# A change to a kernel

A Trainium2 kernel in raw Bass. Each change is traced through the code before it is run; then its result is given, and at the end why.

## The inputs

The reference program's inputs, by name, type and shape:

~~~text
x: float32 [625, 512]
src: int32 [20000]
dst: int32 [20000]
edge_weight: float32 [20000]
node_vec: float32 [625]
L0_gnn_W0_1: float32 [512, 512]
L0_gnn_W1_1: float32 [512, 512]
L0_gnn_b1: float32 [512]
L0_gnn_W0_2: float32 [512, 512]
L0_gnn_W1_2: float32 [512, 512]
L0_gnn_b2: float32 [512]
L0_mix_Wq: float32 [512, 512]
L0_mix_bq: float32 [512]
L0_mix_Wk: float32 [512, 512]
L0_mix_bk: float32 [512]
L0_mix_Wv: float32 [512, 512]
L0_mix_bv: float32 [512]
L0_mix_Wo: float32 [512, 512]
L0_mix_bo: float32 [512]
L0_mix_temperature: float32 [1]
L0_ffn_w_gate: float32 [1408, 512]
L0_ffn_w_up: float32 [1408, 512]
L0_ffn_w_down: float32 [512, 1408]
L1_gnn_W: float32 [1024, 512]
L1_gnn_b: float32 [512]
L1_mix_Wq: float32 [512, 512]
L1_mix_Wkv: float32 [1024, 512]
L1_ffn_Wg: float32 [512, 8]
L1_ffn_W1: float32 [8, 512, 1024]
L1_ffn_b1: float32 [8, 1024]
L1_ffn_W2: float32 [8, 1024, 512]
L1_ffn_b2: float32 [8, 512]
L2_gnn_W1: float32 [512, 1024]
L2_gnn_att_src1: float32 [4, 256]
L2_gnn_att_dst1: float32 [4, 256]
L2_gnn_b1: float32 [1024]
L2_gnn_W2: float32 [1024, 1024]
L2_gnn_att_src2: float32 [4, 256]
L2_gnn_att_dst2: float32 [4, 256]
L2_gnn_b2: float32 [1024]
L2_gnn_fcW: float32 [1024, 512]
L2_gnn_fcb: float32 [512]
L2_mix_Wq: float32 [512, 512]
L2_mix_Wk: float32 [512, 512]
L2_mix_Wv: float32 [512, 512]
L2_mix_Wo: float32 [512, 512]
L2_mix_omega_q: float32 [64, 64]
L2_mix_omega_k: float32 [64, 64]
L2_ffn_Wr: float32 [15, 512]
L2_ffn_br: float32 [15]
L2_ffn_W1: float32 [16, 512, 2048]
L2_ffn_b1: float32 [16, 2048]
L2_ffn_W2: float32 [16, 2048, 512]
L2_ffn_b2: float32 [16, 512]
L3_gnn_weight: float32 [512, 512]
L3_mix_Wq: float32 [512, 512]
L3_mix_bq: float32 [512]
L3_mix_Wk: float32 [512, 512]
L3_mix_bk: float32 [512]
L3_mix_Wv: float32 [512, 512]
L3_mix_bv: float32 [512]
L3_mix_Wo: float32 [512, 512]
L3_mix_bo: float32 [512]
L3_mix_W1: float32 [512, 128]
L3_mix_b1: float32 [128]
L3_mix_W2: float32 [128, 512]
L3_mix_b2: float32 [512]
L3_mix_g1: float32 [512]
L3_mix_be1: float32 [512]
L3_mix_g2: float32 [512]
L3_mix_be2: float32 [512]
L3_ffn_w_up: float32 [128, 512]
L3_ffn_w_down: float32 [512, 128]
~~~

## The kernel

This version passes the check below. Parts that the changes do not touch are left out, as marked.

~~~python
from contextlib import ExitStack
import numpy as np
import concourse.bass as bass
from concourse import mybir
ALU = mybir.AluOpType
ACT = mybir.ActivationFunctionType
AX = mybir.AxisListType
F32 = mybir.dt.float32
F16 = mybir.dt.float16
BF16 = mybir.dt.bfloat16
I32 = mybir.dt.int32
U32 = mybir.dt.uint32
NODES = 625
ROWS = 125
TILES = NODES // ROWS
# ... lines 16 to 20 left out
EDGES = 20000
EDGE_TILES = EDGES // ROWS
QUAD = 4
EDGE_QUADS = EDGE_TILES // QUAD
BANKS = 8
BANK = 512
HEADS, HDIM = 8, 64
# ... lines 28 to 39 left out
ROUND = 1.5 * 2 ** 23
class Signal:
    def __init__(self, sem):
        self.sem, self.count = sem, 0
# ... lines 44 to 46 left out
    def span(self, raises):
# ... lines 48 to 54 left out
        self.psum = ctx.enter_context(nc.psum_tensor("psum", [128, BANKS, BANK], F32))
# ... lines 56 to 69 left out
def turned(rows, cols, source, ident, at=0):
    return ("turn", rows, at, cols, (source, ident))
def fill(nc, bank, products):
    for kind, rows, at, cols, terms in products:
# ... lines 74 to 82 left out
def rows_of(t):
    return slice(t * ROWS, (t + 1) * ROWS)
def chunk(c):
    return slice(c * 128, (c + 1) * 128)
class Scope:
    made = 0
# ... lines 89 to 93 left out
def signals(nc, ctx, tag):
    held = []
    def signal(name):
        held.append(nc.alloc_semaphore(tag + name))
        return held[-1]
    def clear():
        numbers = sorted(sem.num for sem in held)
        for first in numbers:
            if first - 1 not in numbers:
                end = first
                while end in numbers:
                    end += 1
                nc.gpsimd.sem_clear(range(first, end))
        for sem in held:
# ... lines 108 to 124 left out
class RowNorm:
    def __init__(self, core, sb, signal, ones, src, dst, eps=1e-5):
        self.core, self.src, self.dst, self.eps = core, src, dst, eps
# ... lines 128 to 134 left out
        self.moments_taken, self.roots_taken = signal("moments_taken"), signal("roots_taken")
        self.rows_normed = signal("rows_normed")
    def on_vector(self, dve):
        nc, done, y, q = self.core.nc, self.core.vector_done, self.y[:, :], self.q[:, :]
        def step(last):
            last.then_inc(done.sem, 1)
            dve.wait_ge(done.sem, done.up())
# ... lines 142 to 147 left out
        nc.vector.tensor_scalar(self.ve[:, :], self.mv[:, :, 1], self.eps, None, ALU.add).then_inc(self.moments_taken, 1)
        dve.wait_ge(self.roots_taken, 1)
# ... lines 150 to 157 left out
    def on_scalar(self, act):
        nc = self.core.nc
        nc.scalar.activation(self.unused[:, :], self.ones, ACT.Sqrt)
        act.wait_ge(self.moments_taken, 1)
        nc.scalar.activation(self.root[:, :], self.ve[:, :], ACT.Sqrt).then_inc(self.roots_taken, 1)
class GroupNorm:
    def __init__(self, core, sb, signal, ones, src, dst, groups, eps=1e-5, like=None):
        self.core, self.src, self.dst, self.groups, self.eps, self.ones = core, src, dst, groups, eps, ones
# ... lines 166 to 173 left out
        self.moments_taken, self.roots_taken = signal("moments_taken"), signal("roots_taken")
# ... lines 175 to 177 left out
    def on_vector(self, dve, g, last):
        nc, done, (a, b) = self.core.nc, self.core.vector_done, self.groups[g]
        y, q, ve = self.y[:, a:b], self.q[:, a:b], self.ve[:, a:b]
        def step(last):
            last.then_inc(done.sem, 1)
            dve.wait_ge(done.sem, done.up())
# ... lines 184 to 187 left out
        nc.vector.tensor_scalar(ve, self.mv[:, a:b, 1], self.eps, None, ALU.add).then_inc(self.moments_taken, 1)
        dve.wait_ge(self.roots_taken, g + 1)
# ... lines 190 to 199 left out
    def on_scalar(self, act, g):
        a, b = self.groups[g]
        act.wait_ge(self.moments_taken, g + 1)
        self.core.nc.scalar.activation(self.root[:, a:b], self.ve[:, a:b], ACT.Sqrt).then_inc(self.roots_taken, 1)
class TailNorm:
    def __init__(self, core, sb, signal, src, dst, groups, before=None, eps=1e-5):
        self.core, self.src, self.dst, self.groups, self.eps = core, src, dst, groups, eps
# ... lines 207 to 222 left out
    def on_vector(self, dve, g, last):
        nc, done, (a, b) = self.core.nc, self.core.vector_done, self.groups[g]
        y, q, ve, shift = [v[:, a:b] for v in (self.y, self.q, self.ve, self.shift)]
        def step(last):
            last.then_inc(done.sem, 1)
            dve.wait_ge(done.sem, done.up())
# ... lines 229 to 232 left out
        nc.vector.tensor_scalar(ve, self.mv[:, a:b, 1], self.eps, None, ALU.add).then_inc(self.moments_taken, 1)
        dve.wait_ge(self.moments_taken, self.groups_before + g + 1)
        dve.wait_ge(self.roots_taken, self.groups_before + g + 1)
        step(nc.vector.reciprocal(y, self.root[:, a:b]))
        step(nc.vector.scalar_tensor_tensor(out=q, in0=y, scalar=-0.5, in1=ve, op0=ALU.mult, op1=ALU.mult))
        step(nc.vector.tensor_tensor(q, q, y, ALU.mult))
        step(nc.vector.scalar_tensor_tensor(out=y, in0=q, scalar=1.5, in1=y, op0=ALU.add, op1=ALU.mult))
# ... lines 240 to 243 left out
    def take_roots(self, act, g):
        a, b = self.groups[g]
        act.wait_ge(self.moments_taken, self.groups_before + g + 1)
        self.core.nc.scalar.activation(self.root[:, a:b], self.ve[:, a:b], ACT.Sqrt).then_inc(self.roots_taken, 1)
    def on_scalar(self, act, g, first=0):
        act.wait_ge(self.group_scaled, self.groups_before + g + 1)
        a, b = self.groups[g]
        for t in range(max(a, first), b):
            self.core.nc.scalar.activation(self.dst[:, t, :], self.src[:, t, :], ACT.Identity, bias=self.shift[:, t:t + 1],
                                           scale=self.y[:, t:t + 1]).then_inc(self.rows_normed, 1)
def w_view(w):
    return w.rearrange("(c p) n -> p c n", p=128)
def bcast(v, parts=ROWS):
    return v.rearrange("(a n) -> a n", a=1).to_broadcast([parts, v.shape[0]])
def layer0(core, c, d):
# ... lines 259 to 262 left out
    WIN = 32
    WINDOWS = (NODES + WIN - 1) // WIN
# ... lines 265 to 267 left out
    with ExitStack() as ctx:
# ... lines 269 to 278 left out
        temp = sb("temp", [ROWS, 1])
        signal = signals(nc, ctx, "a0_")
# ... lines 281 to 288 stand in the diff
            "gate_landed2", "up_landed0", "up_landed1", "up_landed2", "sized", "compared", "signed", "ternary", "quantised",
            "x_cut", "x_split", "multiplied", "factors_landed"]}
        sem.update({n: core.by_pool[n].sem for n in ("staged0", "staged1", "shares_stored", "down_landed")})
        share_landed = [signal(f"share_landed{j}") for j in range(9)]
        used = [signal(f"one_hots_used{b}") for b in range(QUAD)]
        made = [signal(f"one_hots_made{b}") for b in range(QUAD)]
        with ExitStack() as early:
            sb1 = Scope(nc, early, "a0e_")
# ... lines 297 to 305 stand in the diff
            mod1 = sb1("mod1", [ROWS, EDGE_TILES], BF16)
            piece = sb1("piece", [ROWS, 3, EDGE_TILES], BF16)
            node_i = sb1("node_i", [ROWS, 640], I32)
            node = sb1("node", [ROWS, 640], F16)
            first32 = sb1("first32", [ROWS, WIN], BF16)
# ... lines 311 to 321 stand in the diff
            mv = sb1("mv", [ROWS, TILES, 2])
            ve = sb1("ve", [ROWS, TILES])
            root = sb1("root", [ROWS, TILES])
            y = sb1("y", [ROWS, TILES])
            q = sb1("q", [ROWS, TILES])
# ... lines 327 to 334 stand in the diff
            def staged(n):
                i, t, w, a, b = parts[n]
# ... lines 337 to 339 left out
            LOADS = 2 * WINDOWS
            def load_step(engine, steps, n):
# ... lines 342 to 354 stand in the diff
                    nc.gpsimd.memset(c.ones[:, :], 1.0)
                    nc.gpsimd.memset(c.below[:, :], 0.0)
# ... lines 357 to 363 left out
                    nc.gpsimd.iota(node_i[:, :], [[1, 640]], base=1, channel_multiplier=0)
                    nc.gpsimd.iota(start_i[:, :], [[1, 1]], base=0, channel_multiplier=WIN)
                    nc.gpsimd.memset(zero[:, :], 0.0).then_inc(sem["constants_made"], 1)
# ... lines 367 to 389 left out
                    for k in range(WINDOWS):
# ... lines 391 to 395 left out
                def _(pe):
# ... lines 397 to 401 left out
                    def project(k, t):
                        if t == 0:
# ... lines 404 to 417 stand in the diff
                        pe.wait_ge(sem["normed"], t + 1)
                        for_act(("turn", t), [turned(128, ROWS, c.xn[:, t, chunk(m)], c.ident[0:ROWS, 0:ROWS], at=128 * m)
                                              for m in range(CH)])
                    for t in range(TILES):
                        pe.wait_ge(sem["scalar_freed"], for_scalar.nth(("turn", t)))
                        project("q", t)
                        if t == 0:
# ... lines 425 to 431 stand in the diff
                                             start=True, stop=True).then_inc(sem["spread_filled"], 1)
                        if t >= 2:
                            pe.wait_ge(sem["steps_known"], 1)
                            for n in range(5 * (t - 2), 5 * (t - 1)):
                                load_step(pe, steps, n)
                    for t in range(TILES):
                        project("k", t)
                        for n in range(5 * (t + 3), 5 * (t + 4)):
                            load_step(pe, steps, n)
# ... lines 441 to 469 stand in the diff
                        n = for_scalar.meet(name)
                        act.wait_ge(sem["scalar_filled"], n + 1)
                        return for_scalar.bank(n)
# ... lines 473 to 485 stand in the diff
                        act.wait_ge(sem[f"staged{n % 2}"], 16 * (n // 2 + 1))
                        for g in range(w * (b - a) // 128):
# ... lines 488 to 491 left out
                    act.wait_ge(sem["constants_made"], 1)
                    nc.scalar.activation(warm[:, :], c.ones[0:ROWS, 0:1], ACT.Sqrt)
# ... lines 494 to 502 stand in the diff
                    nc.scalar.activation(col[:, 0, :], cols_i[:, 0, :], ACT.Copy, bias=1.0)
                    act.wait_ge(sem["dst_landed"], 16)
                    nc.scalar.activation(col[:, 1, :], cols_i[:, 1, :], ACT.Copy)
                    act.wait_ge(sem["rows_landed"], 16)
                    nc.scalar.activation(quad[:, :], quad_i[:, :], ACT.Copy).then_inc(sem["iotas_cast"], 1)
# ... lines 508 to 511 left out
                    for t in range(TILES):
                        project("q", t)
                    for t in range(TILES):
                        project("k", t)
                    for k in range(WINDOWS):
                        if k < len(between) and between[k]:
                            if between[k] == ("h", 0):
# ... lines 519 to 532 stand in the diff
                    done = core.vector_done
                    def step(last):
                        last.then_inc(done.sem, 1)
                        dve.wait_ge(done.sem, done.up())
# ... lines 537 to 544 left out
                    nc.vector.tensor_scalar(ve[:, :], mv[:, :, 1], LN_EPS, None, ALU.add).then_inc(sem["moments_taken"], 1)
                    dve.wait_ge(sem["roots_taken"], 1)
                    step(nc.vector.reciprocal(y[:, :], root[:, :]))
                    step(nc.vector.tensor_tensor(q[:, :], y[:, :], y[:, :], ALU.mult))
                    dve.wait_ge(sem["moments_taken"], 1)
                    step(nc.vector.tensor_tensor(q[:, :], q[:, :], ve[:, :], ALU.mult))
                    step(nc.vector.tensor_scalar(q[:, :], q[:, :], -0.5, 1.5, ALU.mult, ALU.add))
                    step(nc.vector.tensor_tensor(y[:, :], y[:, :], q[:, :], ALU.mult))
                    for t in range(TILES):
# ... lines 554 to 584 stand in the diff
                    nc.vector.tensor_copy(piece[:, 0, :], rest[:, 0, :])
                    step(nc.vector.tensor_scalar(col[:, 2, :], col[:, 1, :], 1.0 / WIN, -(WIN / 2 - 0.5) / WIN, ALU.mult,
                                                 ALU.add))
                    nc.vector.tensor_tensor(rest[:, 1, :], rest[:, 0, :], piece[:, 0, :], ALU.subtract)
                    step(nc.vector.tensor_scalar(col[:, 3, :], col[:, 2, :], ROUND, None, ALU.add))
                    nc.vector.tensor_copy(piece[:, 1, :], rest[:, 1, :])
                    step(nc.vector.tensor_scalar(col[:, 2, :], col[:, 3, :], ROUND, None, ALU.subtract))
                    nc.vector.tensor_tensor(rest[:, 2, :], rest[:, 1, :], piece[:, 1, :], ALU.subtract)
                    step(nc.vector.scalar_tensor_tensor(out=col[:, 3, :], in0=col[:, 2, :], scalar=-float(WIN),
# ... lines 594 to 596 left out
                    table = tables[:, :, :].rearrange("p t (a n) -> p t a n", a=4)
                    nc.vector.tensor_tensor(table[:, :, 0, :],
                                            first32[:, :].unsqueeze(1).to_broadcast([ROWS, EDGE_TILES, WIN]),
                                            mod1[:, :].unsqueeze(2).to_broadcast([ROWS, EDGE_TILES, WIN]),
                                            ALU.is_equal).then_inc(sem["targets_made"], 1)
                    steps = ([], [])
                    dve.wait_ge(sem["steps_known"], 1)
# ... lines 604 to 606 left out
                    for a in range(3):
                        last = nc.vector.tensor_tensor(table[:, :, 1 + a, :], table[:, :, 0, :],
                                                       piece[:, a, :].unsqueeze(2).to_broadcast([ROWS, EDGE_TILES, WIN]),
# ... lines 610 to 612 left out
                    for k in range(WINDOWS):
# ... lines 614 to 616 left out
                                load_step(dve, steps, n)
                        last = nc.vector.scalar_tensor_tensor(out=key[:, k, :], in0=col[:, 2, :], scalar=float(k),
# ... lines 619 to 641 stand in the diff
                        sync.dma_start(dst, src).then_inc(sem[name], 16)
                    for i, (t0, t1) in enumerate(X_PARTS):
# ... lines 644 to 647 left out
                    get(quad_i[:, :], d["dst_rows"].rearrange("(r n) -> r n", n=QUAD * ROWS), "rows_landed")
# ... lines 649 to 665 left out
        bias = sb2("bias", [ROWS, 5, DIM])
# ... lines 667 to 698 left out
        def share_slot(n):
            i, k, a, b = pieces[n]
            slot, of = (n % 5, early_slots) if n < EARLY else ((n - EARLY) % 4, late_slots)
            use = n // 5 if n < EARLY else (n - EARLY) // 4
            return of[slot][:, 0:b - a], share_landed[slot if n < EARLY else 5 + slot], 16 * (use + 1)
        def wait_for_weight(engine, n):
            i, k, a, b = pieces[n]
            engine.wait_ge(sem[("gate_landed", "up_landed")[i] + str(a // BANK) if i < 2 else "down_landed"], 16)
# ... lines 707 to 712 left out
        before = len(for_scalar.names)
        for_scalar, for_vector = Turns([core.bank(j) for j in range(4)]), Turns([core.bank(4 + j) for j in range(4)])
        with nc.Block() as block:
# ... lines 716 to 830 left out
            def _(act):
# ... lines 832 to 835 left out
                def keep_h1(m, half):
                    a, b = HALVES[half]
                    nc.scalar.activation(h1T[:, m, a:b], take(("h1", m, a))[:, 0:b - a], ACT.Relu,
                                         bias=b1[:, m:m + 1]).then_inc(sem["scalar_freed"], 1)
# ... lines 840 to 891 left out
                def begin_up(f):
                    for j, (a, b) in enumerate(HALVES):
# ... lines 894 to 897 left out
                        nc.scalar.activation(acc[:, j, 0:b - a], bank[:, 0:b - a], ACT.Copy,
                                             scale=factors[:, f:f + 1]).then_inc(sem["scalar_freed"], 1)
# ... lines 900 to 932 left out
            def _(dve):
                done = core.vector_done
                def step(last):
                    last.then_inc(done.sem, 1)
                    dve.wait_ge(done.sem, done.up())
# ... lines 938 to 990 left out
                nc.vector.tensor_tensor(
                    by_head(qk[:, :, :]), by_head(qkv[:, 2, :, :]),
                    s["f"][:, :].unsqueeze(2).to_broadcast([ROWS, TH, HDIM]), ALU.mult).then_inc(sem["weighed"], 1)
# ... lines 994 to 1049 left out
                def finish_up(f):
                    for j, (a, b) in enumerate(HALVES):
                        sums = acc[:, j, 0:b - a]
                        dve.wait_ge(sem["scalar_freed"], before + for_scalar.nth(("up", f, a, 0)))
                        for k in range(1, CH):
                            nc.vector.scalar_tensor_tensor(
                                out=sums, in0=take(("up", f, a, k))[:, 0:b - a], scalar=factors[:, k * FT + f:k * FT + f + 1],
                                in1=sums, op0=ALU.mult, op1=ALU.add).then_inc(sem["vector_freed"], 1)
# ... lines 1058 to 1077 left out
            def _(sync):
                for i, name in enumerate(["mix_bq", "mix_bk", "mix_bv", "mix_bo", "gnn_b2"]):
                    for lo, hi in ROW_PARTS:
                        sync.dma_start(bias[lo:hi, i, :], bcast(d["L0_" + name], hi - lo)).then_inc(sem["bias_landed"], 16)
# ... lines 1082 to 1113 left out
def layer1_attention(core, c, d, ahead):
    nc = core.nc
    EPS = 1e-6
    with ExitStack() as ctx:
# ... lines 1118 to 1135 left out
        sem = {n: signal(n) for n in [
            "scalar_filled", "scalar_freed", "vector_filled", "vector_freed", "cleared", "wk_landed", "wv_landed",
            "wq_landed", "w_landed", "b_landed", "low_made", "exponents_done", "mapped", "kv_made", "divided",
            "weights_saved", "gate_landed", "gat_landed", "att1_landed", "att2_landed", "att_folded"]}
# ... lines 1140 to 1144 left out
        with nc.Block() as block:
# ... lines 1146 to 1251 left out
            def _(dve):
                done = core.vector_done
                def step(last):
                    last.then_inc(done.sem, 1)
                    dve.wait_ge(done.sem, done.up())
# ... lines 1257 to 1281 left out
                def add_out(t):
                    for j in range(2):
# ... lines 1284 to 1288 left out
                        nc.vector.tensor_tensor(part, view[:, :, 0:128].rearrange("p a (i e) -> p a i e", i=2),
                                                r.unsqueeze(3).to_broadcast([ROWS, 2, 2, HDIM]), ALU.mult).then_inc(
# ... lines 1291 to 1296 left out
                def fold_attention(halves_of_chunks):
                    for _ in range(halves_of_chunks):
# ... lines 1299 to 1307 left out
                        weights = stage[:, k, :] if layer else ahead.W1[:, k, :]
# ... lines 1309 to 1368 left out
            def _(sync):
# ... lines 1370 to 1385 left out
                for lo, hi in ROW_PARTS:
                    sync.dma_start(c.saved_AT[lo:hi], c.AT[lo:hi, :, :]).then_inc(sem["weights_saved"], 16)
# ... lines 1388 to 1391 left out
def layer1_ffn(core, c, d, ahead):
    nc = core.nc
    FT = FF1 // 128
    with ExitStack() as ctx:
# ... lines 1396 to 1400 left out
        S = sb("S", [ROWS, TILES, EXP1])
# ... lines 1402 to 1407 left out
        at = sb("at", [ROWS, TILES, EXP1])
# ... lines 1409 to 1427 left out
        sem = {n: signal(n) for n in [
            "scalar_filled", "scalar_freed", "vector_filled", "vector_freed", "place_made", "less_max", "exponents_done",
            "shares_known", "ranked", "chosen", "b1_landed", "b2_landed", "w1_landed0", "w1_landed1",
            "w2_landed0", "w2_landed1", "rows_stored", "rows_got0", "rows_got1", "rows_added", "loops_added",
            "xn_stored", "picked", "indexed", "rows_in0", "rows_in1"]}
# ... lines 1433 to 1435 left out
        with nc.Block() as block:
# ... lines 1437 to 1559 left out
            def _(act):
# ... lines 1561 to 1582 left out
                def keep_hidden(e):
                    for f in range(FT):
                        nc.scalar.activation(hT[:, f, :], take(("hidden", e, f))[:, 0:TOP1], ACT.Gelu,
                                             bias=b1[:, e, f:f + 1]).then_inc(sem["scalar_freed"], 1)
# ... lines 1587 to 1592 left out
                def keep_masks(t):
                    for s0 in (0, 4):
                        n = min(4, TILES - s0)
                        nc.scalar.activation(
                            masked[:, t, s0 * ROWS:(s0 + n) * ROWS].rearrange("p (t n) -> p t n", n=ROWS),
                            take(("mask", t, s0))[0:ROWS, :].rearrange("p (t n) -> p t n", n=128)[:, 0:n, 0:ROWS],
                            ACT.Relu, scale=-1e30, bias=peak[0:ROWS, :]).then_inc(sem["scalar_freed"], 1)
# ... lines 1600 to 1615 left out
                nc.scalar.activation(S[:, :, :], S[:, :, :], ACT.Exp).then_inc(sem["exponents_done"], 1)
# ... lines 1617 to 1648 left out
            def _(dve):
                done = core.vector_done
                def step(last):
                    last.then_inc(done.sem, 1)
                    dve.wait_ge(done.sem, done.up())
# ... lines 1654 to 1659 left out
                def order(e):
# ... lines 1661 to 1684 left out
                    weights = nc.vector.scalar_tensor_tensor(out=gate[:, :, e], in0=rank[:, 0, :, e], scalar=float(TOP1),
# ... lines 1686 to 1699 left out
                def number(e):
# ... lines 1701 to 1703 left out
                    nc.vector.tensor_scalar(found[:, e % 2, :, 1], got_numbers[:, :, 1], float(ROWS), None, ALU.mult).then_inc(
# ... lines 1705 to 1734 left out
                nc.vector.tensor_tensor(S[:, :, :], S[:, :, :], wide(row), ALU.subtract).then_inc(sem["less_max"], 1)
# ... lines 1736 to 1825 left out
def layer2_attention(core, c, d, ahead):
# ... lines 1827 to 1829 left out
    with ExitStack() as ctx:
# ... lines 1831 to 1833 left out
        bias, bf = arena[0:ROWS, 14756:15780], arena[0:ROWS, 15780:16292]
# ... lines 1835 to 1845 left out
        both = sb("both", [128, 128])
# ... lines 1847 to 1874 left out
        sem = {n: signal(n) for n in [
            "cleared", "scalar_filled", "scalar_freed", "vector_filled", "vector_freed",
            "scored", "tops_taken", "shifts_made", "low_added", "higher_taken", "exponents_done", "weighted",
            "features_made", "kv_made", "heads_divided", "bias1_landed", "bf_landed", "bias_added", "wq_landed",
            "wk_landed", "omega_landed", "wv_landed", "wo_landed", "w20_landed", "w21_landed", "bias2_landed",
            "fc_landed", "weights_back", "rows_filled", "routes_landed"]}
        norm = GroupNorm(core, sb, signal, c.ones[0:ROWS, 0:1], c.x, c.xn, [(0, TILES - 1), (TILES - 1, TILES)])
        for_scalar, for_vector = Turns([core.bank(j) for j in range(4)]), Turns([core.bank(4 + j) for j in range(4)])
        with nc.Block() as block:
# ... lines 1884 to 1904 left out
            def _(pe):
# ... lines 1906 to 1917 left out
                def used(name):
# ... lines 1919 to 1940 left out
                def project(L, j, t):
                    if L:
                        terms = [(outT[:, k, rows_of(t)], W2[j][:, k, :]) for k in range(2 * CH)]
                    else:
                        terms = [(c.xnT[:, k, rows_of(t)], W1[:, k, j * DIM:(j + 1) * DIM]) for k in range(CH)]
                    for_act(("h", L, j, t), [product(ROWS, terms, DIM)])
# ... lines 1947 to 1956 left out
                def shifts(L, hd):
# ... lines 1958 to 2104 left out
            def _(act):
# ... lines 2106 to 2126 left out
                def shifts(L, hd):
# ... lines 2128 to 2135 left out
                    for s in range(TILES):
                        last = nc.scalar.activation(u[:, hd % 2, s, :], lowB, ACT.Identity,
                                                    bias=a_low[:, s, hd:hd + 1])
# ... lines 2139 to 2147 left out
                def query(k, m, a0, b0):
                    bank = take((k, m, a0))
                    nc.scalar.activation(T[k][:, m, a0:b0], bank[:, 0:b0 - a0], ACT.Copy, scale=HDIM ** -0.5)
                    nc.scalar.activation(sq[:, m, a0:b0], bank[:, 0:b0 - a0], ACT.Square,
                                         scale=HDIM ** -0.5).then_inc(sem["scalar_freed"], 1)
                def features(k):
                    for m in range(CH):
                        for a0, b0 in HALVES:
                            nc.scalar.activation(T[k][:, m, a0:b0], take(("project", k, m, a0))[:, 0:b0 - a0],
                                                 ACT.Exp).then_inc(sem["scalar_freed"], 1)
                            nc.scalar.activation(sq[:, m, a0:b0], take(("norm", k, m, a0))[:, 0:b0 - a0], ACT.Exp,
                                                 scale=-0.5).then_inc(sem["scalar_freed"], 1)
# ... lines 2160 to 2242 left out
                def step(last):
                    last.then_inc(done.sem, 1)
                    dve.wait_ge(done.sem, done.up())
# ... lines 2246 to 2436 left out
def layer2_ffn(core, c, d, ahead):
# ... lines 2438 to 2443 left out
    LIST = 64
# ... lines 2445 to 2450 left out
    with ExitStack() as local:
        sb = Scope(nc, local, "e2_")
        spare, used = ahead.W1[:, :, :].rearrange("p c n -> p (c n)"), []
# ... lines 2454 to 2489 left out
        with ExitStack() as inner:
# ... lines 2491 to 2496 left out
            V = sb2("V", [COLS, 5])
# ... lines 2498 to 2601 left out
                        sync.wait_ge(sem["summed"], end)
# ... lines 2603 to 2703 left out
                        last.then_inc(sem["summed"], 1)
# ... lines 2705 to 2723 left out
                    nc.tensor.matmul(small[0:ROWS, 464:464 + EXP2], col("shift")[0:EXP2, :].to_broadcast([EXP2, ROWS]),
                                     c.ident[0:EXP2, 0:EXP2], start=True, stop=True).then_inc(sem["spread"], 1)
# ... lines 2726 to 2862 left out
                        act.wait_ge(sem["summed"], s + 1)
# ... lines 2864 to 2901 left out
                    def step(last):
                        last.then_inc(done.sem, 1)
                        dve.wait_ge(done.sem, done.up())
# ... lines 2905 to 3257 left out
def layer3(core, c, d, out):
# ... lines 3259 to 3265 left out
    with ExitStack() as ctx:
# ... lines 3267 to 3280 left out
        V = sb("V", [ROWS, TILES, DIM])
# ... lines 3282 to 3294 left out
        scale = sb("scale", [128, 2])
# ... lines 3296 to 3310 left out
        sem = {n: signal(n) for n in [
            "scalar_filled", "scalar_freed", "vector_filled", "vector_freed", "cleared", "wq_landed", "wk_landed",
            "wv_landed", "wo_landed", "wg_landed", "gains_landed", "bv_landed", "late_landed", "ffn_landed", "sized",
            "widened", "inverse_made", "flows_kept", "clipped", "exponents_done", "sink_made", "source_made",
            "queries_scaled", "keys_scaled", "kv_made", "attended", "rows_rounded", "hidden_rounded", "tile_done",
            "stored", "gains_folded"]}
# ... lines 3317 to 3577 left out
                def step(last):
                    last.then_inc(done.sem, 1)
                    dve.wait_ge(done.sem, done.up())
# ... lines 3581 to 3679 left out
                step(nc.vector.tensor_tensor(b1[:, :], b1[:, :], take("shift")[:, 0:1], ALU.add))
# ... lines 3681 to 3705 left out
                        nc.vector.tensor_tensor(c.x[:, t, :], c.x[:, t, :], take(("last", t))[0:ROWS, :],
                                                ALU.add).then_inc(sem["vector_freed"], 1)
# ... lines 3708 to 3785 left out
                sync.wait_ge(sem["stored"], 16 * TILES * len(ROW_PARTS))
# ... lines 3787 to 3808 left out
        core = Core(nc, ctx)
# ... lines 3810 to 3814 left out
        c.AT = sb("weights_from_to", [ROWS, TILES, NODES])
        c.CT = sb("edges_from_to", [ROWS, TILES, NODES])
        c.ident = sb("ident", [128, 128])
# ... lines 3818 to 3892 left out
~~~

## The check

Each version is built for the chip and then run in the instruction-level simulator with its race detector on. The run must end, and the outputs must be finite and agree with the reference within bounds. A version can fail by a data race, a semaphore race, a deadlock, NaN or inf, wrong values, a read of memory that it has not written, or a refusal by the build. The simulator fills memory that was never written with NaN and refuses most reads of bytes that still belong to an earlier tile. The race detector takes semaphore waits and drains, with what follows from them, as order. Queue order serves between TensorE's matmuls and transposes, except in the row-tile case below; on another engine it does not order a compute instruction's write after an earlier compute instruction's read, whatever the distance. It also counts as data races, when nothing orders them, two engines on one PSUM bank and 32-partition quadrant, reads included; two matmuls from different row tiles of one tiling mode into one bank and quadrant; and two Pool instructions in which different Q7 cores both read or both write the same 16 partitions, the cores being counted from each operand's start partition. A wait on an engine's compute instruction covers its earlier compute instructions. Most reads of SBUF or PSUM bytes last written under another tensor's name are refused, padding included.

## Change 1, to the kernel above

~~~diff
--- before.py
+++ after.py
@@ -281,8 +281,8 @@
         sem = {n: signal(n) for n in [
             "constants_made", "x_landed0", "x_landed1", "src_landed", "dst_landed", "rows_landed", "weight_landed", "node_landed",
             "targets_made", "wq_landed", "wk_landed", "wv_landed", "w11_landed", "w01_landed", "w12_landed", "wo_landed", "w02_landed",
-            "moments_taken", "roots_taken", "normed", "selector_made", "iotas_cast", "least_taken", "spread_filled",
-            "spans_known", "steps_known", "tables_made", "scalar_filled", "scalar_freed", "summed", "copied", "turned", "stored",
+            "moments_taken", "roots_taken", "normed", "iotas_cast", "least_taken", "spread_filled",
+            "spans_known", "steps_known", "tables_made", "scalar_filled", "scalar_freed", "summed", "added", "stored",
             "scaled", "biased", "squashed", "flows_known", "exponents_done", "weighed", "scaled_h", "bias_landed", "vector_filled",
             "vector_freed", "small_landed",
             "stage_read", "shares_known", "gate_landed0", "gate_landed1",
@@ -297,9 +297,7 @@
             tables = sb1("tables", [ROWS, EDGE_TILES, 4 * WIN], BF16)
             key = sb1("key", [ROWS, WINDOWS, EDGE_TILES])
             ring = sb1("ring", [ROWS, QUAD, 640], BF16)
-            sel = sb1("sel", [128, 2 * WIN])
             warm = sb1("warm", [ROWS, 1])
-            S = sb1("S", [128, 2, NODES])
             cols_i = sb1("cols_i", [ROWS, 2, EDGE_TILES], I32)
             col = sb1("col", [ROWS, 4, EDGE_TILES])
             rest = sb1("rest", [ROWS, 3, EDGE_TILES])
@@ -311,11 +309,11 @@
             zero = sb1("zero", [ROWS, BANK], BF16)
             quad_i = sb1("quad_i", [EDGE_QUADS, QUAD * ROWS], I32)
             quad = sb1("quad", [EDGE_QUADS, QUAD * ROWS])
-            least = sb1("least", [EDGE_QUADS, 2])
+            least = sb1("least", [EDGE_QUADS, 2 * QUAD])
             start_i = sb1("start_i", [WINDOWS, 1], I32)
             start = sb1("start", [WINDOWS, 2])
-            order = sb1("order", [WINDOWS, 2, EDGE_QUADS])
-            inside = sb1("inside", [WINDOWS, 2, EDGE_QUADS])
+            order = sb1("order", [WINDOWS, 2, EDGE_TILES])
+            inside = sb1("inside", [WINDOWS, 2, EDGE_TILES])
             span = sb1("span", [WINDOWS, 2])
             step_i = sb1("step_i", [WINDOWS, 2], I32)
             stats = sb1("stats", [ROWS, TILES, 6])
@@ -327,8 +325,9 @@
             for_scalar = Turns([core.bank(5), core.bank(6), core.bank(7)])
             sums = [core.psum[:, 0:2, :].rearrange("p b n -> p (b n)"), core.psum[:, 2:4, :].rearrange("p b n -> p (b n)")]
             turns = core.bank(4)
-            tables_of = tables[:, :, :].rearrange("p (q b) n -> p q (b n)", b=QUAD)
-            between = [("v", t) for t in range(TILES)] + [None] * (2 * TILES) + [("h", t) for t in range(TILES)]
+            STARTS = EDGE_TILES - QUAD + 1
+            tables_of = [tables[:, b:b + STARTS, :] for b in range(QUAD)]
+            between = [("v", t) for t in range(TILES)] + [None] * (2 * TILES) + [("h", t) for t in range(TILES - 1)]
             natural = [d[f"L0_ffn_w_{k}_rows"].rearrange("(p t) n -> p t n", p=128) for k in ("gate", "up", "down")]
             parts = [(i, t, 2 if t + 2 <= FT else 1, 0, DIM) for i in range(2) for t in range(0, FT, 2)]
             parts += [(2, t, 1, a, b) for t in range(CH) for a, b in ((0, 768), (768, FFN0))]
@@ -342,13 +341,18 @@
                 ends, shifts = steps
                 k = n % WINDOWS
                 if n < WINDOWS:
-                    ends.append(engine.value_load(step_i[k:k + 1, 1:2], min_val=k + 2, max_val=EDGE_QUADS * (k + 1) + 1))
+                    ends.append(engine.value_load(step_i[k:k + 1, 1:2], min_val=QUAD * (k + 1) + 1,
+                                                  max_val=EDGE_TILES * (k + 1) + 1))
                 else:
-                    shifts.append(engine.value_load(step_i[k:k + 1, 0:1], min_val=-EDGE_QUADS * WINDOWS - 1,
-                                                    max_val=EDGE_QUADS))
-            def quad_at(n, shift):
-                return nc.s_assert_within(n + shift, 0, EDGE_QUADS - 1,
-                                          skip_runtime_bounds_check_because="the quads of a window end within EDGE_QUADS")
+                    shifts.append(engine.value_load(step_i[k:k + 1, 0:1], min_val=-EDGE_TILES * WINDOWS - 1,
+                                                    max_val=EDGE_TILES))
+            def tile_at(n, shift):
+                return nc.s_assert_within(n + shift, 0, STARTS - 1,
+                                          skip_runtime_bounds_check_because="the tiles of a window end within EDGE_TILES")
+            def window_sums(k):
+                return sums[k % 2][0:ROWS, 0:TILES * 4 * WIN].rearrange("p (s a n) -> p s a n", s=TILES, a=4)
+            def window_nodes(k):
+                return slice(k * WIN, min((k + 1) * WIN, NODES))
             with nc.Block() as block:
                 @block.gpsimd
                 def _(gp):
@@ -404,14 +408,13 @@
                             pe.wait_ge(sem[landed[k]], 16)
                         for_act((k, t), [product(ROWS, [(c.xnT[:, m, rows_of(t)], W[slot[k]][:, m, :])
                                                         for m in range(CH)], DIM)])
-                    def turn_window(k):
-                        pe.wait_ge(sem["copied"], k + 1)
-                        if k:
-                            pe.wait_ge(sem["stored"], k)
-                        for s in range(TILES):
-                            last = nc.tensor.matmul(turns[0:ROWS, 64 * s:64 * s + 2 * WIN], S[:, k % 2, rows_of(s)],
-                                                    sel[:, :], start=True, stop=True)
-                        last.then_inc(sem["turned"], 1)
+                    def begin_window(k):
+                        if k >= 2:
+                            pe.wait_ge(sem["added"], k - 1)
+                        nc.tensor.matmul(sums[k % 2][0:ROWS, 0:512], zero[:, 0:ROWS], zero[:, :],
+                                         start=True, stop=False, skip_group_check=True)
+                        nc.tensor.matmul(sums[k % 2][0:ROWS, 512:640], zero[:, 0:ROWS], zero[:, 0:128],
+                                         start=True, stop=False, skip_group_check=True)
                     steps = ([], [])
                     pe.wait_ge(sem["constants_made"], 1)
                     for t in range(TILES):
@@ -425,7 +428,7 @@
                             pe.wait_ge(sem["least_taken"], 1)
                             fill(nc, turns, [turned(WINDOWS, EDGE_QUADS, least[:, i:i + 1].to_broadcast([EDGE_QUADS, WINDOWS]),
                                                     c.ident[0:EDGE_QUADS, 0:EDGE_QUADS], at=i * EDGE_QUADS)
-                                             for i in range(2)]).then_inc(sem["spread_filled"], 1)
+                                             for i in range(2 * QUAD)]).then_inc(sem["spread_filled"], 1)
                         if t == 1:
                             pe.wait_ge(sem["spans_known"], 1)
                             nc.tensor.matmul(turns[0:WINDOWS, 0:1], c.above[0:WINDOWS, 0:WINDOWS], span[:, 1:2],
@@ -441,29 +444,22 @@
                     ends, shifts = steps
                     pe.wait_ge(sem["tables_made"], 1)
                     for k in range(WINDOWS):
-                        if k >= 2:
-                            pe.wait_ge(sem["copied"], k - 1)
-                        nc.tensor.matmul(sums[k % 2][:, 0:512], zero[:, 0:128], zero[:, :],
-                                         start=True, stop=False, skip_group_check=True)
-                        nc.tensor.matmul(sums[k % 2][:, 512:NODES], zero[:, 0:128], zero[:, 0:NODES - 512],
-                                         start=True, stop=False, skip_group_check=True)
+                        begin_window(k)
                         if k < len(between) and between[k]:
                             project(*between[k])
-                        with pe.Fori(ends[k - 1] if k else 1, ends[k], 1) as n:
-                            quad_no = quad_at(n, shifts[k])
+                        with pe.Fori(ends[k - 1] if k else 1, ends[k], QUAD) as n:
+                            tile = tile_at(n, shifts[k])
                             for b in range(QUAD):
-                                weights = tables_of[:, bass.ds(quad_no, 1), 128 * b:128 * (b + 1)].rearrange(
-                                    "p a n -> p (a n)")
+                                targets = tables_of[b][:, bass.ds(tile, 1), :].rearrange("p a n -> p (a n)")
                                 pe.wait_ge(made[b], n)
-                                nc.tensor.matmul(sums[k % 2][:, 0:512], weights, ring[:, b, 0:512],
-                                                 start=False, stop=False, skip_group_check=True)
-                                nc.tensor.matmul(sums[k % 2][:, 512:NODES], weights, ring[:, b, 512:NODES],
-                                                 start=False, stop=False, skip_group_check=True).then_inc(used[b], 1)
-                        nc.tensor.matmul(sums[k % 2][:, 512:NODES], zero[:, 0:128], zero[:, 0:NODES - 512],
+                                for s in range(TILES):
+                                    last = nc.tensor.matmul(sums[k % 2][0:ROWS, 128 * s:128 * (s + 1)],
+                                                            ring[:, b, rows_of(s)], targets,
+                                                            start=False, stop=False, skip_group_check=True)
+                                last.then_inc(used[b], QUAD)
+                        nc.tensor.matmul(sums[k % 2][0:ROWS, 512:640], zero[:, 0:ROWS], zero[:, 0:128],
                                          start=False, stop=True, skip_group_check=True).then_inc(sem["summed"], 1)
-                        if k:
-                            turn_window(k - 1)
-                    turn_window(WINDOWS - 1)
+                    project("h", TILES - 1)
                 @block.scalar
                 def _(act):
                     def take(name):
@@ -473,13 +469,6 @@
                     def project(k, t):
                         dst = hw[:, t, :] if k == "h" else qkv[:, "qkv".index(k), t, :]
                         nc.scalar.activation(dst, take((k, t))[0:ROWS, :], ACT.Copy).then_inc(sem["scalar_freed"], 1)
-                    def store_window(k):
-                        n = min(WIN, NODES - k * WIN)
-                        act.wait_ge(sem["turned"], k + 1)
-                        block5 = turns[0:ROWS, 0:64 * TILES].rearrange("p (s n) -> p s n", n=64)
-                        nc.scalar.activation(c.CT[:, :, k * WIN:k * WIN + n], block5[:, :, 0:n], ACT.Copy)
-                        nc.scalar.activation(c.AT[:, :, k * WIN:k * WIN + n], block5[:, :, WIN:WIN + n],
-                                             ACT.Copy).then_inc(sem["stored"], 1)
                     def sum_group(n):
                         i, t, w, a, b = parts[n]
                         groups = staged(n).rearrange("p (g e) -> p g e", e=128)
@@ -494,9 +483,10 @@
                     nc.scalar.activation(node[:, :], node_i[:, :], ACT.Copy)
                     nc.scalar.activation(first32[:, :], node_i[:, 0:WIN], ACT.Copy)
                     nc.scalar.activation(start[:, 0:1], start_i[:, :], ACT.Copy)
-                    nc.scalar.activation(order[:, 0, :], node_i[0:WINDOWS, 0:EDGE_QUADS], ACT.Copy, bias=float(EDGE_QUADS + 1),
-                                         scale=-1.0)
-                    nc.scalar.activation(order[:, 1, :], node_i[0:WINDOWS, 0:EDGE_QUADS], ACT.Copy)
+                    ranks = node_i[0:WINDOWS, 0:EDGE_TILES].rearrange("p (q b) -> p b q", b=QUAD)
+                    nc.scalar.activation(order[:, 0, :].rearrange("p (b q) -> p b q", b=QUAD), ranks, ACT.Copy,
+                                         bias=float(EDGE_TILES + 1), scale=-1.0)
+                    nc.scalar.activation(order[:, 1, :].rearrange("p (b q) -> p b q", b=QUAD), ranks, ACT.Copy)
                     act.wait_ge(sem["moments_taken"], 1)
                     nc.scalar.activation(root[:, :], ve[:, :], ACT.Sqrt).then_inc(sem["roots_taken"], 1)
                     act.wait_ge(sem["src_landed"], 16)
@@ -519,14 +509,12 @@
                                 act.wait_ge(sem["shares_known"], 1)
                             project(*between[k])
                         act.wait_ge(sem["summed"], k + 1)
-                        if k >= 2:
-                            act.wait_ge(sem["turned"], k - 1)
-                        nc.scalar.activation(S[:, k % 2, :], sums[k % 2][:, 0:NODES], ACT.Copy).then_inc(sem["copied"], 1)
-                        if k:
-                            store_window(k - 1)
+                        at = window_nodes(k)
+                        nc.scalar.activation(c.CT[:, :, at], window_sums(k)[:, :, 0, 0:at.stop - at.start],
+                                             ACT.Copy).then_inc(sem["stored"], 1)
                         for n in range(2 * k, min(2 * k + 2, len(parts))):
                             sum_group(n)
-                    store_window(WINDOWS - 1)
+                    project("h", TILES - 1)
                     act.wait_ge(sem["stored"], WINDOWS)
                 @block.vector
                 def _(dve):
@@ -554,31 +542,33 @@
                         nc.vector.tensor_scalar(c.xn[:, t, :], c.x[:, t, :], mv[:, t, 0:1], y[:, t:t + 1],
                                                 ALU.subtract, ALU.mult).then_inc(sem["normed"], 1)
                     dve.wait_ge(sem["iotas_cast"], 1)
-                    nc.vector.tensor_reduce(least[:, 0:1], quad[:, :], AX.X, ALU.min)
-                    nc.vector.tensor_reduce(least[:, 1:2], quad[:, :], AX.X, ALU.max).then_inc(sem["least_taken"], 1)
+                    by_tile = quad[:, :].rearrange("q (b e) -> q b e", b=QUAD)
+                    nc.vector.tensor_reduce(least[:, 0:QUAD], by_tile, AX.X, ALU.min)
+                    nc.vector.tensor_reduce(least[:, QUAD:2 * QUAD], by_tile, AX.X, ALU.max).then_inc(sem["least_taken"], 1)
                     dve.wait_ge(sem["spread_filled"], 1)
                     nc.vector.tensor_scalar(start[:, 1:2], start[:, 0:1], float(WIN), None, ALU.add).then_inc(done.sem, 1)
                     dve.wait_ge(done.sem, done.up())
-                    step(nc.vector.tensor_scalar(inside[:, 0, :], turns[0:WINDOWS, 0:EDGE_QUADS], start[:, 1:2], None,
+                    step(nc.vector.tensor_scalar(inside[:, 0, :], turns[0:WINDOWS, 0:EDGE_TILES], start[:, 1:2], None,
                                                  ALU.is_lt))
-                    step(nc.vector.scalar_tensor_tensor(out=inside[:, 1, :], in0=turns[0:WINDOWS, EDGE_QUADS:2 * EDGE_QUADS],
+                    step(nc.vector.scalar_tensor_tensor(out=inside[:, 1, :], in0=turns[0:WINDOWS, EDGE_TILES:2 * EDGE_TILES],
                                                         scalar=start[:, 0:1], in1=inside[:, 0, :], op0=ALU.is_ge,
                                                         op1=ALU.mult))
                     step(nc.vector.tensor_tensor(order[:, :, :], order[:, :, :],
-                                                 inside[:, 1, :].unsqueeze(1).to_broadcast([WINDOWS, 2, EDGE_QUADS]),
+                                                 inside[:, 1, :].unsqueeze(1).to_broadcast([WINDOWS, 2, EDGE_TILES]),
                                                  ALU.mult))
                     step(nc.vector.tensor_reduce(span[:, :], order[:, :, :], AX.X, ALU.max))
-                    step(nc.vector.tensor_scalar(span[:, 0:1], span[:, 0:1], -1.0, float(EDGE_QUADS), ALU.mult, ALU.add))
-                    step(nc.vector.tensor_scalar(span[:, 0:1], span[:, 0:1], float(EDGE_QUADS - 1), None, ALU.min))
-                    step(nc.vector.scalar_tensor_tensor(out=span[:, 1:2], in0=span[:, 0:1], scalar=1.0, in1=span[:, 1:2],
-                                                        op0=ALU.add, op1=ALU.max))
-                    nc.vector.tensor_tensor(span[:, 1:2], span[:, 1:2], span[:, 0:1], ALU.subtract).then_inc(
-                        sem["spans_known"], 1)
+                    step(nc.vector.scalar_tensor_tensor(out=span[:, 1:2], in0=span[:, 1:2], scalar=-float(EDGE_TILES),
+                                                        in1=span[:, 0:1], op0=ALU.add, op1=ALU.add))
+                    step(nc.vector.tensor_scalar(span[:, 1:2], span[:, 1:2], 1.0, 1.5, ALU.max, ALU.add))
+                    step(nc.vector.tensor_scalar(span[:, 1:2], span[:, 1:2], 1.0 / QUAD, ROUND, ALU.mult, ALU.add))
+                    nc.vector.tensor_scalar(span[:, 1:2], span[:, 1:2], -ROUND, float(QUAD), ALU.add,
+                                            ALU.mult).then_inc(sem["spans_known"], 1)
                     dve.wait_ge(sem["spans_known"], 1)
+                    step(nc.vector.tensor_tensor(span[:, 0:1], span[:, 0:1], span[:, 1:2], ALU.max))
                     dve.wait_ge(sem["spread_filled"], 2)
-                    nc.vector.tensor_tensor(start[:, 0:1], span[:, 0:1], turns[0:WINDOWS, 0:1], ALU.subtract)
+                    nc.vector.tensor_tensor(start[:, 0:1], span[:, 0:1], turns[0:WINDOWS, 0:1], ALU.add)
                     step(nc.vector.tensor_tensor(start[:, 1:2], span[:, 1:2], turns[0:WINDOWS, 0:1], ALU.add))
-                    nc.vector.tensor_scalar(step_i[:, 0:1], start[:, 0:1], -1.0, None, ALU.add)
+                    nc.vector.tensor_scalar(step_i[:, 0:1], start[:, 0:1], -1.0, float(EDGE_TILES - 1), ALU.mult, ALU.add)
                     nc.vector.tensor_scalar(step_i[:, 1:2], start[:, 1:2], 1.0, None, ALU.add).then_inc(
                         sem["steps_known"], 1)
                     dve.wait_ge(sem["weight_landed"], 16)
@@ -619,23 +609,27 @@
                                                               in1=col[:, 0, :], op0=ALU.is_equal, op1=ALU.mult)
                     step(last)
                     dve.wait_ge(sem["constants_made"], 1)
-                    nc.vector.tensor_copy(sel[:, 0:WIN], c.ident[:, 0:WIN])
-                    step(nc.vector.tensor_tensor(sel[:, WIN:2 * WIN], c.ident[:, WIN:2 * WIN], c.ident[:, 2 * WIN:3 * WIN],
-                                                 ALU.add))
-                    step(nc.vector.tensor_tensor(sel[:, WIN:2 * WIN], sel[:, WIN:2 * WIN], c.ident[:, 3 * WIN:4 * WIN],
-                                                 ALU.add))
                     nc.vector.engine_nop().then_inc(sem["tables_made"], 1)
                     ends, shifts = steps
+                    def add_pieces(k):
+                        at = window_nodes(k)
+                        dve.wait_ge(sem["stored"], k + 1)
+                        nc.vector.tensor_reduce(c.AT[:, :, at],
+                                                window_sums(k)[:, :, 1:4, 0:at.stop - at.start].rearrange("p s a n -> p s n a"),
+                                                AX.X, ALU.add).then_inc(sem["added"], 1)
                     for b in range(QUAD):
                         dve.sem_inc(used[b], 1)
-                    keys_of = key[:, :, :].rearrange("p k (q b) -> p k q b", b=QUAD)
                     for k in range(WINDOWS):
-                        with dve.Fori(ends[k - 1] if k else 1, ends[k], 1) as n:
-                            quad_no = quad_at(n, shifts[k])
+                        with dve.Fori(ends[k - 1] if k else 1, ends[k], QUAD) as n:
+                            tile = tile_at(n, shifts[k])
                             for b in range(QUAD):
                                 dve.wait_ge(used[b], n)
-                                nc.vector.tensor_scalar(ring[:, b, :], node[:, :], keys_of[:, k, bass.ds(quad_no, 1), b],
-                                                        None, ALU.is_equal).then_inc(made[b], 1)
+                                nc.vector.tensor_scalar(ring[:, b, :], node[:, :], key[:, k, b:b + STARTS][:, bass.ds(tile, 1)],
+                                                        None, ALU.is_equal).then_inc(made[b], QUAD)
+                        if k:
+                            add_pieces(k - 1)
+                    add_pieces(WINDOWS - 1)
+                    dve.wait_ge(sem["added"], WINDOWS)
                 @block.sync
                 def _(sync):
                     def get(dst, src, name):
~~~

### Trace

1. The hunks in order.
- Semaphores: `selector_made`, `copied` and `turned` go, `added` comes.
- Buffers: `sel` and `S` go. `least` becomes [40, 8]; `order` and `inside` become [20, 2, 160].
- `STARTS` = 157, `tables_of[b]` are shifted views, and `between` loses ("h", 4), leaving 19 entries.
- `load_step` bounds are now in tiles. `tile_at`, `window_sums` and `window_nodes` are new.
- PE: `begin_window` waits on `added`; the spread has 8 turns in bank 4. The window loop steps by 4, takes `ring` as stationary and writes 5 blocks of 128 columns. `project("h", 4)` comes last.
- ACT: `store_window` goes, `order` is written permuted, and CT is copied straight from `sums`.
- DVE: per-tile min and max, new span arithmetic, `add_pieces`, and `made` is raised by 4.

2. Shapes and banks. WINDOWS = 656 // 32 = 20. `sums[0]` is banks 0-1 and `sums[1]` is banks 2-3. The matmul for s writes columns 128s..128s+128: s = 0..3 fall in the first bank and s = 4 in the second, so none crosses a bank. The stationary `ring[:, b, rows_of(s)]` is [125, 125] bf16 and the moving `targets` is [125, 128] bf16, so K = 125 on both. The spread takes 8 × 40 = 320 columns of bank 4, within 512. Each DVE instruction printed has at most one PSUM tensor input, and the PSUM reads are fp32.

3. Accumulation bits. The Trainium skill, "PSUM — Partial Sum Buffer", states that a starting matmul clears the bits of its whole bank on the quadrants written. `begin_window` has one `start=True` per bank, 125 partitions covering four quadrants, columns 0:512 and 512:640. Every later matmul adds onto those zeros. `project` writes banks 5-7. All 640 columns read by `window_sums` are written on partitions 0..124.

4. Layout of `order`. Turn i lands at column 40i. Columns 0:160 hold minima at (b, q) for tile 4q+b, and columns 160:320 hold maxima. `ranks` reads `node_i` (values 1..160) as "p (q b) -> p b q", so position (b, q) holds 4q+b+1. That equals tile + 1 and matches the layout. `order[:, 0]` = 161 − (tile+1) = 160 − tile.

5. Span arithmetic, with first tile f and last tile l. span0 = 160 − f and span1 = l + 1.
- Count c = span1 − 160 + span0 = l − f + 1, then max(c, 1) + 1.5, divided by 4 and rounded.
- c=1: 0.625→1. c=4: 1.375→1. c=5: 1.625→2. c=8: 2.375→2. c=160: 40.375→40. No tie occurs, so len = 4·ceil(c/4).
- An empty window gives −160, then 1, then len 4.
- span0 = max(160 − f, len). With P the sum of earlier lengths (from `c.above`, whose making is left out), shift = 159 − span0 − P and end = P + len + 1.
- First trip n = P + 1, so tile = 160 − span0 = min(f, 160 − len).
- Last trip: tile = start + len − 4 ≤ 156 = STARTS − 1, and tile + 3 ≤ 159.
- Coverage: start + len − 1 is at least l in both cases. Extra tiles have key 0, and `node` starts at 1, so their one-hots are zero.
- Bounds: end ≥ 4(k+1)+1 holds; shift ≤ 155 and ≥ −1 − 3040, within −3201.

6. Is the write `span[:, 0:1] = max(...)` ordered? PE reads only `span[:, 1:2]`, which DVE only reads from then on. `dve.wait_ge(sem["spans_known"], 1)` orders it after the last write and after the earlier read of span0. The write to `start[:, 0:1]` without a `step` is covered by the following `step`. Earlier readers of `start` were stepped. DVE's reads of bank 4 precede `spans_known`, which PE awaits before the prefix matmul.

7. Ring semaphores.
- `used[b]` starts at 1 and `made[b]` at 0.
- n=1: DVE passes `used ≥ 1` and makes made = 4. PE needs made ≥ 1, passes, and makes used = 5.
- n=5: DVE needs used ≥ 5, met exactly by PE's last matmul of trip 1, and made = 8. PE needs made ≥ 5, which 4 does not meet and 8 does.
- Trip j has n = 4j+1. PE's wait is met only by increment j+1, made = 4j+4. Increment j+2 needs used ≥ 4j+5, which comes after PE's wait.
- Each wait has one possible satisfier, although PE's threshold lies between 4j and 4j+4. The Trainium skill does not say that such a threshold is refused.
- n is continuous over windows, since each length is a multiple of 4.

8. Window handshake.
- PE: `summed` → ACT copy → `stored` → DVE `add_pieces` → `added` → PE `begin_window(k+2)`.
- ACT and DVE on one bank: `dve.wait_ge(sem["stored"], k + 1)` separates them.
- PE rewriting `sums[k % 2]`: `added ≥ k − 1` means `add_pieces(k − 2)` is done, and that follows ACT's copy k − 2.
- While DVE reads window k−1, PE writes window k in the other two banks. ACT's copy k is on those other banks too.
- ACT copy k against DVE's read k−2 on the same banks: `summed` k+1 follows `begin_window(k)`, which follows `added` k−1.
- The closing matmul's increment covers the earlier matmuls in PE order.

9. Can the handshake deadlock?
- DVE finishes loop k, then waits for `stored` k, which needs `summed` k from window k−1. PE has finished that window.
- PE's `begin_window(k+1)` needs `added` k from that same `add_pieces(k−1)`. DVE's last trip of loop k needs only PE's previous trip.
- DVE's first trip of window k+1 needs PE's last trip of k, which waits on nothing later.
- ACT at k does `project` before its `summed` wait, in PE's order.
- k=19: both engines skip `between`, and both do ("h", 4) after the loop, in the same order.
- ACT's `shares_known` wait at k=15 has its producer left out; its position is unchanged.

10. Removed waits. `copied` and `turned` guarded `S` and `turns`, which the loop no longer touches. PE's `stored` wait guarded bank 4 only. The two `step`s on `sel` go, but `step(last)` still stands before the `tables_made` increment. No printed line uses `selector_made`.

11. Ends and values.
- Last window: nodes 608..625, 17 columns, and both readers slice 0:17.
- CT[r, s, node] = Σ ring[e, 125s + r] · table0[e, n], the same orientation that the old turn produced.
- AT is the fp32 sum of pieces 1..3 over the innermost axis, which `sel` summed before.
- `dve.wait_ge(sem["added"], 20)` closes DVE's work.
- ACT's last `project` writes `hw[:, 4, :]` and raises `scalar_freed` after the final `stored` increment, so the closing `stored` wait does not cover it. Its reader and the next block's first waits are left out. `finish_up` counts `scalar_freed` from `before`, a total the move does not change.
- SBUF shrinks, since `S` (5000 bytes) goes and `order` and `inside` add 1920.

12. Weighing. No printed line shows a fault. The riskiest new access is the DVE reduce out of `sums[k % 2]` next to ACT's copy and PE's zeroing. It is closed by `dve.wait_ge(sem["stored"], k + 1)` and `pe.wait_ge(sem["added"], k - 1)`. The residual risks are the late `hw` write, whose consumer is left out, and the register-offset moving operand. The forecast is a pass.

Verdict before the run: it passes the check (chance of passing: 77 in 100).

### Result

The version passed the check. It also gave the right result on a Trainium2 chip.

## Why change 1 passed

A near version failed with a data race:

~~~text
PsumBankConflict: PSUM bank conflict (core 0): DVE READ(psum) and the earlier Activation READ(psum) both use PSUM bank 0, partitions 0-31, and nothing orders them: the earlier instruction is Activation instruction #27 and engine DVE is only synchronized with Activation instructions through #24.
Prior Instruction I-1915 : ACT Activation wait:S[a0_summed]>=1 out=[dt.float32@1_edges_from_to_set:[[3125, 125], [625, 5], [1, 32]]] in=[dt.float32@psum_set:[[4096, 125], [128, 5], [1, 32]], 0, 1, 0] func=ActivationFunctionType.Copy  update:S[a0_stored]++1
[cut]
~~~

From that version to this one:

~~~diff
--- before.py
+++ after.py
@@ -411,5 +411,4 @@
                     def begin_window(k):
                         if k >= 2:
-                            pe.wait_ge(sem["stored"], k - 1)
                             pe.wait_ge(sem["added"], k - 1)
                         nc.tensor.matmul(sums[k % 2][0:ROWS, 0:512], zero[:, 0:ROWS], zero[:, :],
@@ -615,5 +614,5 @@
                     def add_pieces(k):
                         at = window_nodes(k)
-                        dve.wait_ge(sem["summed"], k + 1)
+                        dve.wait_ge(sem["stored"], k + 1)
                         nc.vector.tensor_reduce(c.AT[:, :, at],
                                                 window_sums(k)[:, :, 1:4, 0:at.stop - at.start].rearrange("p s a n -> p s n a"),
~~~

The riskiest place is the window's sums, which two engines now read straight from PSUM. ACT copies `window_sums(k)[:, :, 0, ...]` into `c.CT` (columns 128s to 128s+31). DVE reduces `[:, :, 1:4, ...]` into `c.AT` (columns 128s+32 to 128s+127). The columns are disjoint, but the banks and quadrants are shared.

The deciding rule comes from the Trainium skill, "PSUM — Partial Sum Buffer": two engines on one bank and 32-partition quadrant collide, read against read included, even on disjoint columns. The message agrees with it.

The near version had `dve.wait_ge(sem["summed"], k + 1)` in `add_pieces`, the same count that releases ACT, so both readers could start together. The message names I-1915, the ACT copy that waits on `summed` ≥ 1, writes `edges_from_to` and raises `stored`. It is Activation instruction #27, and DVE was synchronized only through #24. The DVE read of bank 0 is likely the reduce of `add_pieces(0)`; its line is cut.

This version has `dve.wait_ge(sem["stored"], k + 1)`, so the reduce starts after the copy completes. `pe.wait_ge(sem["added"], k - 1)` then puts both readers before the zeroing of the same banks two windows later. Before the change only ACT read `sums`. No chip result is given for the near version.

The trace in hindsight. The forecast was right. Step 8 decided it by naming the `stored` wait between the ACT copy and the DVE reduce.

Step 10 is false in part: "`copied` and `turned` guarded `S` and `turns`, which the loop no longer touches". The removed `pe.wait_ge(sem["copied"], k - 1)` also guarded the zeroing of `sums[k % 2]`, which the loop still does. The `added` wait of step 8 takes that duty.

Steps 5 (`c.above`), 9 (`shares_known`) and 11 (the reader of `hw`) rested on left-out lines, and step 7 on a missing rule. The pass settles these for the check, along with the register-offset moving operand. The chip run gave the right result.

To carry over. When a change lets ScalarE and VectorE both read a matmul result from PSUM, check that one waits on the other's completion and not only on the producer. Disjoint columns of one bank and quadrant do not keep them apart.
